# A change to a kernel

A Trainium2 kernel in raw Bass. Each change is traced through the code before it is run; then its result is given, and at the end why.

## The inputs

From the reference program:

~~~python
kernel_name = 'mk_adaln_d1_jaxref_r8_f4a0f6'
~~~

The reference program's inputs, by name, type and shape:

~~~text
L0_attn_x: float32 [2, 1024, 256]
L0_attn_Wq: float32 [256, 2048]
L0_attn_bq: float32 [2048]
L0_attn_Wk: float32 [256, 2048]
L0_attn_bk: float32 [2048]
L0_attn_Wv: float32 [256, 2048]
L0_attn_bv: float32 [2048]
L0_attn_Wo: float32 [2048, 256]
L0_attn_bo: float32 [256]
L0_ffn_wq_gate: int32 [704, 256]
L0_ffn_s_gate: float32 [704]
L0_ffn_wq_up: int32 [704, 256]
L0_ffn_s_up: float32 [704]
L0_ffn_wq_down: int32 [256, 704]
L0_ffn_s_down: float32 [256]
L0_c: float32 [2, 256]
L0_wmod: float32 [256, 1536]
~~~

## The kernel

This version passes the check below. Parts that the changes do not touch are left out, as marked.

~~~python
from contextlib import ExitStack
import numpy as np
import concourse.bass as bass
from concourse import mybir
F32 = mybir.dt.float32
F32R = mybir.dt.float32r
BF16 = mybir.dt.bfloat16
I32 = mybir.dt.int32
ALU = mybir.AluOpType
ACT = mybir.ActivationFunctionType
AX = mybir.AxisListType.X
P = 128
BATCH, SEQ, DIM = 2, 1024, 256
HEADS, DH = 16, 128
# ... lines 15 to 17 left out
KT = DIM // P
NQ = SEQ // P
NTT = TOK // P
CH = 512
NCH = TOK // CH
HM = (HID + P - 1) // P
HLAST = HID - (HM - 1) * P
FULL = HM - 1
PAIRS = HEADS // 2
UNITS = 2 * BATCH
# ... lines 28 to 30 left out
SCALE = DH ** -0.5
# ... lines 32 to 34 left out
COL_BQ, COL_BK, COL_BV = 0, HEADS, 2 * HEADS
COL_C = 3 * HEADS
COL_SG = COL_C + BATCH * KT
COL_SU = COL_SG + HM
COL_SD = COL_SU + HM
NCOLS = COL_SD + KT
SROWS = NCOLS - COL_SG
MOD_SA, MOD_CA, MOD_SB, MOD_CB, MOD_GA, MOD_GB = (KT * j for j in range(6))
LATE_PAIRS = [(which, p) for p in range(HM // 2) for which in range(2)]
DOWN_PAIRS = HM // 2
GU = 8
# ... lines 46 to 64 left out
T_UNIT = sum(T_GROUPS)
def first_group(u, step):
    here = T_GROUPS if u != ALL_UNITS - 1 else [(t + 4) // 4 for t in ORDER]
    return sum(here[:step])
# ... lines 69 to 107 stand in the diff
        make:W10- turn:3.1 turn:4.0 make:W11- scores:6 make:D1 turn:5.0 scores:7 make:D2 turn:5.1""",
    SCALAR_PLAN: """out:K0+ exp:7- turn:6.0- exp:0 out:Q0+ turn:7.0- turn:7.1- high:P0- turn:0.0 exp:1 exp:2
        high:P1- turn:1.0 turn:1.1 exp:3 turn:2.0 exp:4 gated:0 out:D0 turn:3.0
        exp:5 turn:3.1 turn:4.0 out:D1 exp:6 turn:5.0 out:D2 turn:5.1""",
    VECTOR_PLAN: """largest:3 max:0 turn:6.0- turn:7.0- turn:7.1- max:1 low:P0- max:2 turn:0.0 moments:0
        low:P1- max:3 sum:W00- turn:1.0 width:X max:4 turn:1.1 turn:2.0 sum:W01- max:5 turn:3.0 sum:W10- turn:3.1 turn:4.0
        sum:W11- max:6 max:7 turn:5.0 turn:5.1"""}
ENDING = {
    TENSOR_PLAN: """turn:6.0- turn:7.0- turn:7.1- make:P0- make:P1- xn2:0 xn2:1 make:W00- make:W01- make:W10- make:W11-
        xn2:2 xn2:3 ffn:0 ffn:1 ffn:2 ffn:3 ffn:4 ffn:5""",
    SCALAR_PLAN: """exp:7- turn:6.0- turn:7.0- turn:7.1- silu_table:0 high:P0- normal:0 normal:1 normal:2 normal:3
        normal:4 normal:5 normal:6 normal:7 high:P1- h2out:0 h2out:1 h2out:2 silu:0 h2out:3 silu:1 gu:0 silu:2 gu:1 silu:3 gu:2
# ... lines 120 to 128 stand in the diff
    plan = last.get(u, {}).get(plan, plan)
    for token in plan.split():
        what, name = token.rstrip("+-").split(":")
        v = u + {"+": 1, "-": -1}.get(token[-1], 0)
        if what == "split":
            which = "QKVO".index(name)
            n = v // UNITS + (which != WO)
            if v % UNITS == (0 if which == WO else 2) and n < PAIRS and v < ALL_UNITS:
                out.append((what, which, n))
        elif name[0] in "LDXB":
            kind = {"L": "late", "D": "down", "X": "width", "B": "bias"}[name[0]]
            out.append((what, v, (kind, int(name[1:] or 0))))
        elif what in ("float", "largest", "moments", "newton", "normal", "ffn", "silu", "gu", "xn", "xout", "xlow",
                      "gates", "bias", "gated", "xn2", "h2out", "silu_table", "mods"):
            out.append((what, v, (int(name),)))
        elif name[0] in "KQ":
# ... lines 145 to 148 left out
        elif what in ("side", "back"):
# ... lines 150 to 165 left out
FIRST_QK = [("qk", 0, 1, 0), ("qk", 0, 0, 0), ("qk", 0, 1, 1), ("qk", 0, 0, 1)]
FIRST_V = [("v", 0, 0), ("v", 0, 1)]
BEFORE_LOOP = FIRST_QK + FIRST_V + [piece for what, _, piece in unit_plan(TENSOR_PLAN, 0) if what == "make"]
PIECES = FIRST_QK + FIRST_V + [piece for u in range(ALL_UNITS + 1) for what, _, piece in unit_plan(TENSOR_PLAN, u)
                               if what == "make"]
PIECE_AT = {piece: n for n, piece in enumerate(PIECES)}
RANK = {piece: sum(other[0] == piece[0] for other in PIECES[:n]) for piece, n in PIECE_AT.items()}
PER_PASS = {"qk": 4 * UNITS, "v": 2 * UNITS, "pv": 2 * UNITS, "wo": 4 * UNITS, "gate": 0, "bias": 0, "late": 0, "down": 0, "width": 0}
PIECES_PER_PASS = sum(PER_PASS.values())
class Span:
# ... lines 176 to 180 left out
    def count(self, n, per_round):
        return n if self.i is None else self.i * per_round + (n - per_round)
    def pieces(self, piece):
        return self.count(PIECE_AT[piece] + 1, PIECES_PER_PASS)
    def rank(self, piece, more=0):
        return self.count(RANK[piece] + more, PER_PASS[piece[0]])
    def bank(self, piece):
        return PIECE_AT[piece] % 2
    def before(self, piece):
        n = PIECE_AT[piece]
        return PIECES[n - 2] if n >= 2 else None
    def tiles(self, u, step):
        return self.count(u * NQ + step, TILES)
    def passes(self, n):
# ... lines 195 to 200 stand in the diff
        return self.count((u + 1) * each, UNITS * each)
def unit_batch(u):
    return u // 2 % BATCH
def build(nc, x, wq, bq, wk, bk, wv, bv, wo, bo, wq_gate, s_gate, wq_up, s_up, wq_down, s_down, c, wmod,
          cos, sin, out):
    with ExitStack() as ctx:
        def sem(name):
            return ctx.enter_context(nc.semaphore(name))
        base = (nc.sbuf_base + 31) // 32 * 32
        KB = 1024
        A_HTH, A_HTL, A_Y = 0, 16 * KB, 32 * KB
        A_QK, A_V, A_PT = 48 * KB, 80 * KB, 112 * KB
        A_W, A_ROPE, A_RAW, A_P, A_SMALL = 148 * KB, 172 * KB, 188 * KB, 194 * KB, 194 * KB + 512 * P_BLOCKS
# ... lines 214 to 216 left out
        def at(name, offset, shape, dt):
            return nc.alloc_sbuf_tensor_at(name, shape, dt, offset=base + offset)
# ... lines 219 to 221 left out
            small_at[0] += (size + 31) // 32 * 32
            return t
        hT_hi = at("hT_hi", A_HTH, [P, KT, TOK], F32R)
        hT_lo = at("hT_lo", A_HTL, [P, KT, TOK], F32R)
# ... lines 226 to 231 stand in the diff
        pT_lo = at("pT_lo", A_PT + 18 * KB, [P, NQ + 1, CH], F32R)
        w_hi = at("w_hi", A_W, [P, 3, KT, 2 * DH], F32R)
        w_lo = at("w_lo", A_W + 6 * KB, [P, 3, KT, 2 * DH], F32R)
        wo_hi = at("wo_hi", A_WO, [P, 2, DIM], F32R)
        wo_lo = at("wo_lo", A_WO + 2 * KB, [P, 2, DIM], F32R)
        o_hi = at("o_hi", A_O, [P, 2, CH], F32R)
        o_lo = at("o_lo", A_O + 4 * KB, [P, 2, CH], F32R)
        cos_sb = at("cos_sb", A_ROPE, [P, SEQ], F32)
        sin_sb = at("sin_sb", A_ROPE + 4 * KB, [P, SEQ], F32)
        straight = at("straight", A_ROPE + 8 * KB, [P, 2, CH], F32)
        swapped = at("swapped", A_ROPE + 12 * KB, [P, 2, CH], F32)
# ... lines 243 to 250 left out
        cols = small("cols", [P, NCOLS], F32)
        bq_s = small("bq_s", [P, HEADS], F32)
# ... lines 253 to 310 left out
        largest = small("largest", [P, 7], F32)
# ... lines 312 to 318 left out
        ps_r = ctx.enter_context(nc.psum_tensor("ps_r", [P, 2, CH], F32))
# ... lines 320 to 330 left out
        raw_ready = [sem(f"raw_{x}_ready") for x in ("wq", "wk", "wv", "wo")]
# ... lines 332 to 337 left out
        mod_ready = sem("mod_ready")
# ... lines 339 to 349 left out
        w_hi_ready = [sem(f"{x}_hi_ready") for x in ("wq", "wk", "wv", "wo")]
        w_ready = [sem(f"{x}_ready") for x in ("wq", "wk", "wv", "wo")]
        scores_ready = sem("scores_ready")
        max_ready = sem("max_ready")
        exp_ready = sem("exp_ready")
# ... lines 355 to 360 stand in the diff
        side_hi_ready = {t: sem(f"side_hi_ready{t}") for t in SIDE}
        side_ready = {t: sem(f"side_ready{t}") for t in SIDE}
        piece_made = sem("piece_made")
        y_added = sem("y_added")
        straight_ready = sem("straight_ready")
        swapped_ready = [sem(f"swapped_ready{n}") for n in range(2)]
        first_swapped = [sem(f"first_swapped{n}") for n in range(4)]
        rotated = sem("rotated")
        qk_sum = sem("qk_sum")
        qk_hi_ready = sem("qk_hi_ready")
        qk_ready = sem("qk_ready")
# ... lines 372 to 416 left out
        w_buffers = [(w_raw[:, j, :, :], w_hi[:, j, :, :], w_lo[:, j, :, :]) for j in range(3)]
# ... lines 418 to 428 left out
        def rope_buffers(piece):
            return (straight_b, swapped_b) if piece in FIRST_QK[2:] else (straight, swapped)
# ... lines 431 to 454 left out
        def _(sp):
            def load_w(j, n):
# ... lines 457 to 460 left out
                sp.dma_start(w_buffers[j][0], src).then_inc(raw_ready[j], 16)
            def load_x(n):
                sp.dma_start(x_in[:, 4 * n:4 * n + 4, :], x_t[:, 4 * n:4 * n + 4, :]).then_inc(x_ready[n], 16)
            def load_mod(j, part, done):
                sp.dma_start(wmod_a[:, :, j, :], wmod_t[:, :, part, :]).then_inc(done, 16)
            sp.dma_start(c_rows[:, :], c.rearrange("b (k p) -> (b k) p", p=P)).then_inc(c_ready, 16)
# ... lines 467 to 477 left out
            sp.dma_start(cos_sb[:, :], cos).then_inc(tables_ready, 16)
            sp.dma_start(sin_sb[:, :], sin).then_inc(tables_ready, 16)
# ... lines 480 to 482 left out
            for j, part in enumerate((2, 5)):
                sp.dma_start(wmod_g[:, :, j, :], wmod_t[:, :, part, :]).then_inc(wmod_b_ready, 16)
            sp.wait_ge(zeroed, 1)
            for src, r0 in ((s_gate, 0), (s_up, HM)):
                sp.dma_start(s_rows[r0:r0 + HM - 1, :], src[0:(HM - 1) * P].rearrange("(m p) -> m p", p=P))\
                    .then_inc(s_rows_ready, 16)
                sp.dma_start(s_rows[r0 + HM - 1:r0 + HM, 0:HLAST],
                             src[(HM - 1) * P:HID].rearrange("(a p) -> a p", a=1)).then_inc(s_rows_ready, 16)
            sp.dma_start(s_rows[2 * HM:SROWS, :], s_down.rearrange("(k p) -> k p", p=P)).then_inc(s_rows_ready, 16)
            def swap_halves(ps, piece):
# ... lines 493 to 498 stand in the diff
                        .then_inc(first_swapped[RANK[piece]] if piece in FIRST_QK else swapped_ready[q], 16)
            def move_squares(ps, u, step):
                t = ORDER[step]
                sp.wait_ge(squares_ready, ps.sides(u, step, 1))
                sp.dma_start(side_out[SIDE.index(t)], squares[:, 0:(t + 1) * P]).then_inc(side_written[t], 16)
            def move_back(ps, u, step):
                t = ORDER[step]
                sp.wait_ge(side_written[t], ps.units_done(u, 16))
                dst = side_p[SIDE_SLOT[t]][:, 0:(t + 1) * P].rearrange("p (i f) -> p i f", i=P // SQUARE)
                src = side_out[SIDE.index(t)].rearrange("(i p) (j f) -> j p i f", p=SQUARE, j=P // SQUARE)
                for j in range(P // SQUARE):
                    sp.dma_start(dst[j * SQUARE:j * SQUARE + SQUARE, :, :], src[j]).then_inc(side_landed[t], 16)
            def run(ps):
                for u in ps.units:
# ... lines 513 to 520 left out
                    if n < PAIRS and u % UNITS == 1:
                        for j, shared in ((WK, WK), (WQ, WQ), (WV, WO)):
                            sp.wait_ge(w_ready[shared], ps.passes(n))
                            load_w(j, ps.passes(n))
                    if n < PAIRS and u % UNITS == 2:
                        sp.wait_ge(w_ready[WV], ps.passes(n + 1))
# ... lines 527 to 531 left out
            sp.dma_start(wo_all[:, :, :], wo_t).then_inc(wo_all_ready, 16)
            sp.wait_ge(w_ready[WV], 1)
# ... lines 534 to 537 left out
            sp.wait_ge(piece_made, PIECE_AT[("qk", ALL_UNITS - 3, 0, 1)] + 1)
            for n, src in enumerate((wq_gate, wq_up)):
                sp.dma_start(int_main[n][:, :, :], src[0:4 * P, :].rearrange("(m p) d -> p m d", p=P))\
                    .then_inc(ints_ready[n], 16)
                sp.dma_start(int_rest[:, n, 0, :], src[4 * P:5 * P, :]).then_inc(ints_ready[2], 16)
                sp.dma_start(int_rest[0:HLAST, n, 1, :], src[5 * P:HID, :]).then_inc(ints_ready[2], 16)
            run(Span(ALL_UNITS - 3, ALL_UNITS - 2))
            for j in range(4):
                sp.wait_ge(w_ready[j], PAIRS)
            down_src = wq_down.rearrange("(k p) h -> p k h", p=P)
            sp.dma_start(int_down[:, :, 0:HID], down_src).then_inc(ints_ready[3], 16)
            sp.dma_start(int_down[:, :, HID:HM * P], down_src[:, :, FULL * P:HID]).then_inc(ints_ready[3], 16)
            run(Span(ALL_UNITS - 2, ALL_UNITS - 1))
            def load_x2(n):
                sp.dma_start(x2[:, 4 * n:4 * n + 4, :], x_t[:, 4 * n:4 * n + 4, :]).then_inc(x2_in_ready[n], 16)
            sp.wait_ge(scores_ready, (ALL_UNITS - 1) * NQ)
            load_x2(0)
            load_x2(1)
            sp.wait_ge(scores_ready, ALL_UNITS * NQ)
            load_x2(2)
            load_x2(3)
            for first, size in OUT_TILES:
                sp.wait_ge(out_ready, first + size)
                sp.dma_start(out_t[:, first:first + size, :], y[:, first:first + size, :]).then_inc(stored, 16)
            sp.wait_ge(stored, 16 * len(OUT_TILES))
        @block.gpsimd
        def _(pool):
            pool.memset(s_rows[:, :], 0.0).then_inc(zeroed, 1)
            pool.memset(largest[:, :], 0.0).then_inc(largest_cleared, 1)
# ... lines 567 to 569 left out
            pool.affine_select(out=ident[:, :], in_=ident[:, :], compare_op=ALU.not_equal, fill=1.0, base=0,
                               pattern=[[-1, P]], channel_multiplier=1).then_inc(consts_ready, 1)
            pool.affine_select(out=mask_wide[:, SEQ - P:SEQ], in_=mask_wide[:, SEQ - P:SEQ], compare_op=ALU.is_ge,
                               fill=MASKED, base=0, pattern=[[-1, P]], channel_multiplier=1).then_inc(mask_ready, 1)
# ... lines 574 to 594 stand in the diff
                    pool.wait_ge(hT_ready, GROUPS4)
                pool.wait_ge(side_hi_ready[t], ps.units_done(u))
                pool.tensor_tensor(turned_at(t, 0, t + 1)(pT_lo).rearrange("p k (i c) -> p k i c", c=SQUARE), from_squares(side_p[SIDE_SLOT[t]], t)[:, t::-1, :, :],
                                   turned_at(t, 0, t + 1)(pT_hi).bitcast(F32).rearrange("p k (i c) -> p k i c", c=SQUARE),
                                   ALU.subtract).then_inc(side_ready[t], 1)
            w_low(WK, 0)
            w_low(WQ, 0)
            w_low(WV, 0)
            pool.wait_ge(tables_ready, 32)
            for n, piece in enumerate(FIRST_QK):
                buf = rope_buffers(piece)[1][:, n % 2, :]
                pool.wait_ge(first_swapped[n], 32)
                pool.tensor_tensor(buf, buf, sin_sb[:, piece[3] * CH:piece[3] * CH + CH], ALU.mult).then_inc(rotated, 1)
            def run(ps):
                for what, x, piece in ps.work(POOL_PLAN):
                    if what == "rotate":
                        rotate(ps, piece)
                    elif what == "low":
                        qk_low(ps, piece)
                    elif what == "side":
# ... lines 615 to 628 left out
            def add_rows(n, chain):
# ... lines 630 to 632 left out
                pool.tensor_tensor(x2[part], x2[part], y[part], ALU.add).then_inc(x2_ready, 1)
            def gate_wo():
                hi, lo = wo_hi[:, 1, :], wo_lo[:, 1, :]
                pool.wait_ge(piece_made, PIECE_AT[("wo", ALL_UNITS - 3, 1, 1)] + 1)
                pool.tensor_tensor(gated[:, :], hi.bitcast(F32), lo.bitcast(F32), ALU.add).then_inc(pool_chain, 1)
                pool.wait_ge(pool_chain, 5)
                pool.tensor_tensor(gated[:, :], gated[:, :], g_row[0][:, 1, :], ALU.mult).then_inc(gated_ready, 1)
            def gate_wo_low():
                pool.wait_ge(gated_hi_ready, 1)
                pool.tensor_tensor(wo_lo[:, 1, :], gated[:, :], wo_hi[:, 1, :].bitcast(F32), ALU.subtract).then_inc(wo_gated, 1)
# ... lines 643 to 658 left out
            def h2_low(n):
                pool.wait_ge(h2_hi_ready, n + 1)
                part = (slice(None), n % KT, slice(n // KT * CH, n // KT * CH + CH))
                pool.tensor_tensor(hT_lo[part], h2_at(n), hT_hi[part].bitcast(F32), ALU.subtract).then_inc(h2_ready, 1)
# ... lines 663 to 676 left out
            for n in range(NCH * HM - 2):
# ... lines 678 to 683 left out
                low = gu_lo[:, n % GU, :]
                if size == HLAST:
                    low = gu_hi[HLAST:P, n % GU, :]
                    pool.wait_ge(gu_split, n)
                pool.tensor_tensor(low, gu_at(n, size), gu_hi[0:size, n % GU, :].bitcast(F32), ALU.subtract)\
                    .then_inc(gu_split, 1)
                if size == HLAST:
                    pool.wait_ge(gu_split, n + 1)
        @block.scalar
# ... lines 693 to 710 stand in the diff
                                     ps_r[:, ps.bank(piece), :].rearrange("p (b n) -> p b n", b=BATCH), ACT.Copy)\
                    .then_inc(g_ready, 1)
            def qk_high(ps, piece):
# ... lines 714 to 720 stand in the diff
                nc.scalar.activation(v_hi[:, pb % BATCH, 2 * j:2 * j + 2, :],
                                     ps_r[:, ps.bank(piece), :].rearrange("p (t n) -> p t n", t=2),
                                     ACT.Copy).then_inc(v_hi_ready, 1)
            def o_high(ps, piece):
                act.wait_ge(piece_made, ps.pieces(piece))
                nc.scalar.activation(o_hi[:, piece[2], :], ps_r[:, ps.bank(piece), :], ACT.Copy).then_inc(o_hi_ready, 1)
            def col_out(first, size, n, src):
                act.wait_ge(cols_turned, n)
                nc.scalar.activation(cols[:, first:first + size], src[:, 0:size], ACT.Copy).then_inc(cols_ready, 1)
            def mod_out(n, src):
                first, last = ((MOD_SA, MOD_SB), (MOD_SB, MOD_GB + KT))[n]
                nc.scalar.activation(mod[:, first:last, :], src[:, 0:(last - first) * BATCH].rearrange("p (j b) -> p j b", b=BATCH),
                                     ACT.Copy).then_inc(mod_ready, 1)
# ... lines 734 to 745 left out
            def h_out(n):
# ... lines 747 to 752 left out
                nc.scalar.activation(hT_hi[:, k, n // KT * CH:n // KT * CH + CH], src, ACT.Identity, bias=shift,
                                     scale=gain).then_inc(hhi_ready, 1)
            col_out(COL_C, BATCH * KT, 1, ps_s[:, 0, COLS_BANK[0]:SEQ])
            act.wait_ge(cols_ready, 1)
            nc.scalar.activation(tanh_c[:, :], cols[:, COL_C:COL_SG], ACT.Tanh, scale=0.5).then_inc(tanh_ready, 1)
# ... lines 758 to 833 left out
            def down_out(ps, piece):
                n, bank = piece[1], ps.bank(piece)
# ... lines 836 to 838 left out
            def normal(t):
                act.wait_ge(rstd2_ready, t // 8 + 1)
                nc.scalar.activation(xn2[t // 4][:, t % 4, :], x2[:, t, :], ACT.Identity, bias=shift_x2[:, t:t + 1],
                                     scale=rstd[:, t:t + 1]).then_inc(xn2_ready, 1)
            def h2_parts(n, src):
# ... lines 844 to 846 left out
                nc.scalar.activation(hT_hi[:, k, n // KT * CH:n // KT * CH + CH], src, ACT.Identity, bias=shift,
                                     scale=gain).then_inc(h2_hi_ready, 1)
# ... lines 849 to 853 left out
            def gate_silu(n):
# ... lines 855 to 859 left out
                nc.scalar.activation(silu_g[0:size, n % 2, :], ps_s[0:size, n % 2, 0:CH], ACT.Silu,
                                     scale=cols[0:size, COL_SG + m:COL_SG + m + 1])\
# ... lines 862 to 926 left out
        def _(dve):
# ... lines 928 to 943 left out
            def spreads(last, tiles):
# ... lines 945 to 949 left out
                nc.vector.tensor_scalar(var[:, part], mv[:, part, 1], EPS, None, ALU.add).then_inc(var_ready, 1)
# ... lines 951 to 967 left out
            nc.vector.tensor_scalar(silu_c[:, :], silu_c[:, :], 0.5, None, ALU.mult).then_inc(silu_ready, 1)
            norm(x_in, lambda t: xn[:, t, :], range(NTT // 2), lambda n: dve.wait_ge(x_ready[n], 16), xn_ready)
            def gains(n):
                part = (slice(None), slice((MOD_CA, MOD_CB)[n], (MOD_CA, MOD_CB)[n] + KT), slice(None))
                dve.wait_ge(mod_ready, n + 1)
                nc.vector.tensor_scalar(mod[part], mod[part], 1.0, None, ALU.add).then_inc(gain_ready, 1)
            gains(0)
            dve.wait_ge(cols_ready, 2)
            nc.vector.tensor_scalar(bq_s[:, :], cols[:, COL_BQ:COL_BQ + HEADS], SCALE, None, ALU.mult).then_inc(bq_ready, 1)
            def h_low(n):
                dve.wait_ge(hhi_ready, n + 1)
                part = (slice(None), n % KT, slice(n // KT * CH, n // KT * CH + CH))
                nc.vector.tensor_tensor(hT_lo[part], h32[:, n % 4, :], hT_hi[part].bitcast(F32), ALU.subtract)\
                    .then_inc(hT_ready, 1)
            late = slice(NTT // 2, NTT)
            for n in range(GROUPS4 // 2):
                if n in (0, 2):
                    dve.wait_ge(x_ready[2 + n // 2], 16)
                    for t in range(NTT // 2 + 2 * n, NTT // 2 + 2 * n + 4):
                        last = nc.vector.bn_stats(bn[:, t, :], x_in[:, t, :])
# ... lines 988 to 990 left out
            nc.vector.scalar_tensor_tensor(shift_x2[:, late], mv[:, late, 0], -1.0, rstd[:, late], ALU.mult, ALU.mult)\
                .then_inc(shift_ready, 1)
            def qk_add(ps, piece):
                q = RANK[piece] % 2
# ... lines 995 to 1000 stand in the diff
                part = (slice(None), pb % BATCH, slice(2 * j, 2 * j + 2), slice(None))
                nc.vector.tensor_tensor(v_lo[part], ps_r[:, ps.bank(piece), :].rearrange("p (t n) -> p t n", t=2),
                                        v_hi[part].bitcast(F32), ALU.subtract).then_inc(v_ready, 1)
            def o_low(ps, piece):
                chunk = piece[2]
                dve.wait_ge(o_hi_ready, ps.rank(piece, 1))
                nc.vector.tensor_tensor(o_lo[:, chunk, :], ps_r[:, ps.bank(piece), :], o_hi[:, chunk, :].bitcast(F32),
                                        ALU.subtract).then_inc(o_ready, 1)
            def cosine(n):
                buf = rope_buffers(FIRST_QK[n])[0][:, n % 2, :]
                dve.wait_ge(first_swapped[n], 32)
                link(nc.vector.tensor_tensor(buf, buf, cos_sb[:, FIRST_QK[n][3] * CH:FIRST_QK[n][3] * CH + CH], ALU.mult))
            def first_low(n):
                _, unit, which, chunk = FIRST_QK[n]
                dve.wait_ge(qk_hi_ready, n + 1)
                hi, lo = qk_at(unit % 2, which, chunk * CH, CH)
                nc.vector.tensor_tensor(lo, rope_buffers(FIRST_QK[n])[0][:, n % 2, :], hi.bitcast(F32), ALU.subtract)\
                    .then_inc(qk_ready, 1)
# ... lines 1019 to 1037 left out
            def bias_row(ps, piece):
                dve.wait_ge(piece_made, ps.pieces(piece))
# ... lines 1040 to 1046 left out
            def gate_columns():
                gains(1)
                dve.wait_ge(cols_ready, 3)
                gates, scaled = mod[:, MOD_GA:MOD_GB + KT, :], mod[:, MOD_GB:MOD_GB + KT, :]
# ... lines 1051 to 1054 left out
                nc.vector.tensor_tensor(scaled, scaled, cols[:, COL_SD:COL_SD + KT, None].broadcast_to([P, KT, BATCH]),
                                        ALU.mult).then_inc(gates_ready, 1)
# ... lines 1057 to 1079 left out
            def wo_add(ps, piece):
                _, u, chunk, j = piece
# ... lines 1082 to 1088 left out
                total = y
                if u == ALL_UNITS - 1:
                    dve.wait_ge(x2_ready, 3 + chunk)
                    total = x2
# ... lines 1093 to 1133 left out
            def weights_max(which):
# ... lines 1135 to 1143 left out
                else:
                    link(nc.vector.tensor_reduce(largest[:, 6:7], f_down[:, :, :].rearrange("p k h -> p (k h)"), AX, ALU.max,
                                                 apply_absolute_value=True))
                    nc.vector.tensor_reduce(largest_of[:, :], largest[:, :], AX, ALU.max).then_inc(largest_ready, 1)
            def weights_width(ps, piece):
                dve.wait_ge(piece_made, ps.pieces(piece))
# ... lines 1150 to 1164 left out
            def do(ps, what, x, piece):
# ... lines 1166 to 1178 left out
                    weights_width(ps, piece)
                elif what == "ffn":
                    gate_times_up(*piece)
                elif what == "xlow":
                    h_low(*piece)
# ... lines 1184 to 1190 stand in the diff
            run(Span(0, 1))
            with dve.Fori(0, LAST) as i:
                run(Span(1, 1 + UNITS, i))
            run(Span(1 + LAST * UNITS, ALL_UNITS + 1))
            def finish(first, size, src):
                part = (slice(None), slice(first, first + size), slice(None))
                link(nc.vector.tensor_tensor(src, src, g_row[1][:, first // NQ, None, :].broadcast_to([P, size, DIM]), ALU.mult))
                ins = nc.vector.tensor_tensor(y[part], src, x2[part], ALU.add)
# ... lines 1199 to 1210 left out
            nc.vector.tensor_tensor(gu_lo[:, (last - 1) % GU, :], gu_at(last - 1, P),
                                    gu_hi[:, (last - 1) % GU, :].bitcast(F32), ALU.subtract).then_inc(gu_split, 1)
            dve.wait_ge(gu_hi_ready, last + 1)
            dve.wait_ge(gu_split, last)
            nc.vector.tensor_tensor(gu_hi[HLAST:P, last % GU, :], gu_at(last, HLAST),
                                    gu_hi[0:HLAST, last % GU, :].bitcast(F32), ALU.subtract).then_inc(gu_split, 1)
# ... lines 1217 to 1220 left out
        def _(pe):
# ... lines 1222 to 1230 left out
                    return nc.tensor.matmul(out, slo, mhi, start=False, stop=last)
                return nc.tensor.matmul(out, shi, mlo, start=False, stop=last)
            def wait_bank(ps, piece):
                old = ps.before(piece)
                if old is None:
# ... lines 1236 to 1241 stand in the diff
                    pe.wait_ge(o_ready, ps.rank(old, 1))
                elif old[0] == "gate":
                    pe.wait_ge(g_ready, ps.rank(old, 1))
                elif old[0] == "late":
                    pe.wait_ge(late_full, old[1] + 1)
                elif old[0] == "down":
                    pe.wait_ge(down_full, old[1] + 1)
                elif old[0] == "width":
                    pe.wait_ge(wide_ready, 1)
                elif old[0] == "bias":
                    pe.wait_ge(attn_bias_ready, old[1] + 1)
                else:
                    pe.wait_ge(y_added, ps.rank(old, 2))
# ... lines 1255 to 1258 left out
            def make(ps, piece):
                wait_bank(ps, piece)
                dst = ps_r[:, ps.bank(piece), :]
                if piece[0] == "qk":
                    _, u, which, chunk = piece
                    if u % UNITS == 0 and chunk == 0:
                        pe.wait_ge(w_ready[which], ps.passes(u // UNITS + 1))
# ... lines 1266 to 1268 left out
                elif piece[0] == "v":
                    _, pb, j = piece
                    if pb == 1:
                        pe.wait_ge(hT_ready, GROUPS4 // 2 + KT * (j // 2 + 1))
                    if pb % BATCH == 0 and j == 0:
                        pe.wait_ge(w_ready[WV], ps.passes(pb // BATCH + 1))
# ... lines 1275 to 1279 left out
                elif piece[0] == "pv":
                    _, u, chunk = piece
                    b, d0 = unit_batch(u), u % 2 * DH
                    if u % 2 == 0 and chunk == 0:
                        pe.wait_ge(v_ready, ps.rank(("v", u // 2, 3), 1))
# ... lines 1285 to 1304 left out
                elif piece[0] == "down":
                    pe.wait_ge(wf_ready[3], 1)
                    for m in (2 * piece[1], 2 * piece[1] + 1):
                        for k in range(KT):
                            at_ = m % 2 * DIM + k * P
# ... lines 1310 to 1326 left out
                else:
                    _, u, chunk, j = piece
# ... lines 1329 to 1340 left out
            def scores(ps, u, step):
# ... lines 1342 to 1354 left out
            def turn(ps, u, step, j):
# ... lines 1356 to 1359 left out
                bank = (first_group(u, step) + j) % 2
# ... lines 1361 to 1364 left out
                for k in range(k0, k1):
                    at_ = (k if t < 4 else k0 + k1 - 1 - k) - k0
# ... lines 1367 to 1372 left out
            def modulation(n, dst):
                for j in ((0, 1), (2, 3, 4, 5))[n]:
                    for k in range(KT):
                        for kk in range(KT):
                            at_ = (KT * (j - 2 * n) + k) * BATCH
# ... lines 1378 to 1461 left out
            def down_part(out, t, chunk, m, wide_weights):
                slot, at_ = (chunk * HM + m) % GU, t * P
                hi, lo = gu_hi[:, slot, at_:at_ + P], gu_lo[:, slot, at_:at_ + P]
# ... lines 1465 to 1495 left out
            def gate_up_part(dst, chunk, k, weights, wide_weights):
                hi, lo = h_at(k, chunk * CH, CH)
# ... lines 1498 to 1533 left out
def rotary_tables():
    inv_freq = np.float32(1.0) / (10000.0 ** (np.arange(0, DH, 2) / DH)).astype(np.float32)
    freqs = np.arange(SEQ, dtype=np.float32)[None, :] * inv_freq[:, None]
    cos = np.cos(freqs.astype(np.float64)).astype(np.float32)
# ... lines 1538 to 1542 left out
def kernel(**inputs):
# ... lines 1544 to 1547 left out
    cos, sin = rotary_tables()
# ... lines 1549 to 1556 left out
~~~

## The check

Each version is built for the chip and then run in the instruction-level simulator with its race detector on. The run must end, and the outputs must be finite and agree with the reference within bounds. A version can fail by a data race, a semaphore race, a deadlock, NaN or inf, wrong values, a read of memory that it has not written, or a refusal by the build. The simulator fills memory that was never written with NaN and refuses most reads of bytes that still belong to an earlier tile. The race detector takes semaphore waits and drains, with what follows from them, as order. Queue order serves between TensorE's matmuls and transposes, except in the row-tile case below; on another engine it does not order a compute instruction's write after an earlier compute instruction's read, whatever the distance. It also counts as data races, when nothing orders them, two engines on one PSUM bank and 32-partition quadrant, reads included; two matmuls from different row tiles of one tiling mode into one bank and quadrant; and two Pool instructions in which different Q7 cores both read or both write the same 16 partitions, the cores being counted from each operand's start partition. A wait on an engine's compute instruction covers its earlier compute instructions. Most reads of SBUF or PSUM bytes last written under another tensor's name are refused, padding included.

## Change 1, to the kernel above

~~~diff
--- before.py
+++ after.py
@@ -69,39 +69,37 @@
 T_TOTAL = (ALL_UNITS - 1) * T_UNIT + first_group(ALL_UNITS - 1, NQ)
 WQ, WK, WV, WO = range(4)
 TENSOR_PLAN = """make:K0+ make:Q0+ scores:0 turn:6.0- turn:7.0- scores:1 scores:2 turn:7.1- make:P0- turn:0.0
-        make:P1- scores:3 make:W00- make:K1+ scores:4 make:W01- turn:2.0 make:Q1+
-        make:W10- scores:5 make:W11- make:V0 turn:4.0 scores:6 make:V1 turn:5.0 scores:7
-        turn:5.1"""
-SCALAR_PLAN = """out:K0+ exp:7- turn:6.0- exp:0 split:V out:Q0+ turn:7.0- turn:7.1- high:P0- turn:0.0 exp:1 exp:2
-        high:P1- high:K0+ high:Q0+ exp:3 out:K1+ split:K turn:2.0 exp:4 out:Q1+
-        split:Q side:1 exp:5 turn:4.0 high:V0 high:K1+ high:V1 turn:5.0 exp:6 split:O side:3 turn:5.1 high:Q1+"""
-VECTOR_PLAN = """max:0 turn:6.0- turn:7.0- turn:7.1- max:1 low:P0- add:K0+ max:2 side:1 turn:0.0 add:Q0+ low:P1- max:3
-        sum:W00- max:4 sum:W01- turn:2.0 sum:W10- side:3 max:5 sum:W11- add:K1+
-        turn:4.0 max:6 low:V0 add:Q1+ low:V1 max:7 turn:5.0 turn:5.1"""
-POOL_PLAN = """rotate:K0+ split:V rotate:Q0+ low:K0+ low:Q0+ rotate:K1+ split:K rotate:Q1+ split:Q low:K1+ side:1 low:Q1+
-        side:3 split:O"""
-SYNC_PLAN = """swap:K0+ swap:Q0+ side:1 back:1 swap:K1+ swap:Q1+ side:3 back:3"""
+        make:K1+ scores:3 make:Q1+ scores:4 make:P1- make:W00- turn:2.0 scores:5 make:W01- make:W10- turn:4.0 make:V0
+        scores:6 make:W11- make:V1 turn:5.0 scores:7 turn:5.1"""
+SCALAR_PLAN = """out:K0+ exp:7- out:Q0+ turn:6.0- exp:0 turn:7.0- turn:7.1- split:V exp:1 exp:2 high:P0- turn:0.0
+        high:K0+ out:K1+ high:Q0+ out:Q1+ exp:3 split:K exp:4 split:Q high:K1+ high:P1- turn:2.0 high:Q1+
+        side:1 exp:5 turn:4.0 high:V0 side:3 exp:6 split:O high:V1 turn:5.0 turn:5.1"""
+VECTOR_PLAN = """cos:K0+ cos:Q0+ max:0 turn:6.0- max:1 turn:7.0- max:2 turn:7.1- low:P0- side:1 turn:0.0 cos:K1+ max:3
+        cos:Q1+ max:4 side:3 low:P1- sum:W00- turn:2.0 max:5 sum:W01- sum:W10- turn:4.0 low:V0 max:6 sum:W11- low:V1
+        max:7 turn:5.0 turn:5.1"""
+POOL_PLAN = """rotate:K0+ rotate:Q0+ low:K0+ low:Q0+ split:V rotate:K1+ rotate:Q1+ split:K low:K1+ low:Q1+ side:1
+        split:Q side:3 split:O"""
+SYNC_PLAN = """swap:K0+ swap:Q0+ side:1 swap:K1+ swap:Q1+ back:1 side:3 back:3"""
 PLANS_0 = {
     TENSOR_PLAN: """make:P0- make:P1- mods:1 scores:0 xn:4 make:K0+ xn:5 scores:1 make:Q0+ xn:6 xn:7 scores:2 scores:3
         make:B0 turn:0.0 make:B1 scores:4 make:K1+ turn:2.0 scores:5 make:Q1+ make:V0
         turn:4.0 scores:6 make:V1 turn:5.0 scores:7 turn:5.1""",
     SCALAR_PLAN: """exp:0 out:K0+ xout:4 xout:5 exp:1 out:Q0+ xout:6 xout:7 exp:2 turn:0.0 exp:3 high:K0+ high:Q0+
         side:1 exp:4 out:K1+ turn:2.0 out:Q1+ exp:5 turn:4.0 high:V0 high:V1 high:K1+ turn:5.0 exp:6 split:O side:3 turn:5.1 high:Q1+""",
-    VECTOR_PLAN: """max:0 max:1 xlow:4 xlow:5 max:2 side:1 max:3 add:K0+ xlow:6 xlow:7 turn:0.0 sum:B0 add:Q0+ sum:B1
-        max:4 gates:0 turn:2.0 side:3 max:5
-        turn:4.0 max:6 low:V0 add:K1+ low:V1 max:7 turn:5.0 add:Q1+ turn:5.1""",
-    POOL_PLAN: """rotate:K0+ rotate:Q0+ low:K0+ low:Q0+ rotate:K1+ rotate:Q1+ low:K1+ side:1 low:Q1+ side:3 bias:0 split:O"""}
+    VECTOR_PLAN: """max:0 cos:K0+ max:1 xlow:4 cos:Q0+ xlow:5 max:2 side:1 max:3 xlow:6 xlow:7 turn:0.0 sum:B0 sum:B1
+        max:4 gates:0 cos:K1+ turn:2.0 side:3 max:5 cos:Q1+
+        turn:4.0 max:6 low:V0 low:V1 max:7 turn:5.0 turn:5.1""",
+    POOL_PLAN: """rotate:K0+ rotate:Q0+ low:K0+ low:Q0+ rotate:K1+ rotate:Q1+ low:K1+ low:Q1+ side:1 side:3 bias:0 split:O"""}
 PLANS_30 = {
     TENSOR_PLAN: """make:K0+ make:Q0+ scores:0 turn:6.0- turn:7.0- scores:1 scores:2 turn:7.1- make:P0- turn:0.0
-        make:P1- scores:3 make:W00- make:K1+ scores:4 make:W01- turn:2.0 make:Q1+
-        make:W10- scores:5 make:W11- make:L0 make:L1 turn:4.0 scores:6 make:L2 make:L3 turn:5.0 scores:7
-        make:L4 turn:5.1 make:L5""",
-    SCALAR_PLAN: """out:K0+ exp:7- turn:6.0- exp:0 out:Q0+ turn:7.0- turn:7.1- float:3 high:P0- turn:0.0 exp:1 exp:2
-        high:P1- high:K0+ high:Q0+ exp:3 out:K1+ turn:2.0 exp:4 out:Q1+
-        side:1 exp:5 out:L0 turn:4.0 out:L1 high:K1+ out:L2 turn:5.0 out:L3 exp:6 side:3 turn:5.1 out:L4 high:Q1+ out:L5""",
-    VECTOR_PLAN: """largest:0 max:0 turn:6.0- turn:7.0- turn:7.1- max:1 low:P0- add:K0+ max:2 side:1 turn:0.0 add:Q0+ largest:1
-        low:P1- max:3 sum:W00- max:4 sum:W01- turn:2.0 sum:W10- side:3 max:5 sum:W11- add:K1+
-        turn:4.0 max:6 largest:2 add:Q1+ max:7 turn:5.0 turn:5.1"""}
+        make:K1+ scores:3 make:Q1+ scores:4 make:P1- make:W00- turn:2.0 scores:5 make:W01- make:W10- turn:4.0 make:L0 make:W11-
+        make:L1 scores:6 make:L2 make:L3 turn:5.0 scores:7 make:L4 turn:5.1 make:L5""",
+    SCALAR_PLAN: """out:K0+ exp:7- out:Q0+ turn:6.0- exp:0 turn:7.0- turn:7.1- float:3 exp:1 exp:2 high:P0- turn:0.0
+        high:K0+ out:K1+ high:Q0+ out:Q1+ exp:3 exp:4 high:K1+ high:P1- turn:2.0 high:Q1+
+        side:1 exp:5 turn:4.0 out:L0 out:L1 out:L2 turn:5.0 out:L3 exp:6 side:3 turn:5.1 out:L4 out:L5""",
+    VECTOR_PLAN: """cos:K0+ cos:Q0+ largest:0 max:0 turn:6.0- max:1 turn:7.0- max:2 turn:7.1- low:P0- side:1 turn:0.0 cos:K1+ max:3
+        cos:Q1+ max:4 side:3 low:P1- sum:W00- turn:2.0 max:5 sum:W01- sum:W10- largest:1 turn:4.0 max:6 sum:W11- largest:2 max:7
+        turn:5.0 turn:5.1"""}
 PLANS_31 = {
     TENSOR_PLAN: """make:K0+ make:Q0+ scores:0 turn:6.0- turn:7.0- scores:1 scores:2 turn:7.1- make:P0- turn:0.0
         make:P1- scores:3 turn:1.0 make:W00- make:X scores:4 turn:1.1 turn:2.0 make:W01- scores:5 make:D0 turn:3.0
@@ -120,9 +118,9 @@
         silu:4 gu:3 silu:5 gu:4""",
     VECTOR_PLAN: """turn:6.0- turn:7.0- turn:7.1- moments:1 newton:0 low:P0- low:P1- sum:W00- sum:W01-
         sum:W10- sum:W11- moments:2 ffn:0 ffn:1 moments:3 ffn:2 newton:2 ffn:3 ffn:4 ffn:5"""}
-UNIT_29 = {SCALAR_PLAN: """out:K0+ exp:7- turn:6.0- exp:0 out:Q0+ turn:7.0- turn:7.1- high:P0- turn:0.0 exp:1 float:0 exp:2
-        high:P1- high:K0+ high:Q0+ exp:3 float:1 out:K1+ turn:2.0 exp:4 out:Q1+ float:2
-        side:1 exp:5 turn:4.0 high:V0 high:K1+ high:V1 turn:5.0 exp:6 side:3 turn:5.1 high:Q1+"""}
+UNIT_29 = {SCALAR_PLAN: """out:K0+ exp:7- out:Q0+ turn:6.0- exp:0 turn:7.0- turn:7.1- exp:1 exp:2 high:P0- turn:0.0
+        high:K0+ out:K1+ high:Q0+ out:Q1+ exp:3 float:0 exp:4 high:K1+ high:P1- turn:2.0 float:1 high:Q1+
+        side:1 exp:5 turn:4.0 high:V0 float:2 side:3 exp:6 high:V1 turn:5.0 turn:5.1"""}
 def unit_plan(plan, u):
     out = []
     last = {0: PLANS_0, ALL_UNITS - 3: UNIT_29, ALL_UNITS - 2: PLANS_30, ALL_UNITS - 1: PLANS_31, ALL_UNITS: ENDING}
@@ -195,6 +193,10 @@
         return self.count(n, 1)
     def groups(self, u, step, more=0):
         return self.count(u * T_UNIT + first_group(u, step) + more, UNITS * T_UNIT)
+    def swaps(self, piece, earlier=0):
+        return self.count((RANK[piece] - 4 - earlier) // 2 * 32 + 32, PER_PASS["qk"] // 2 * 32)
+    def cosines(self, piece):
+        return self.count(RANK[piece] - 3, PER_PASS["qk"])
     def sides(self, u, step, more=0):
         return self.count(u * N_SIDE + sum(s < step for s in SIDE_STEPS) + more, UNITS * N_SIDE)
     def units_done(self, u, each=1):
@@ -226,6 +228,7 @@
         y = at("y", A_Y, [P, NTT, DIM], F32)
         qk_hi = at("qk_hi", A_QK, [P, 2, 2, SEQ], F32R)
         qk_lo = at("qk_lo", A_QK + 16 * KB, [P, 2, 2, SEQ], F32R)
+        qk_cos = at("qk_cos", A_QK + 16 * KB, [P, 2, 2, SEQ], F32)
         v_hi = at("v_hi", A_V, [P, BATCH, NQ, 2 * DH], F32R)
         v_lo = at("v_lo", A_V + 16 * KB, [P, BATCH, NQ, 2 * DH], F32R)
         pT_hi = at("pT_hi", A_PT, [P, NQ + 1, CH], F32R)
@@ -355,6 +358,7 @@
         turned = sem("turned")
         pT_hi_ready = sem("pT_hi_ready")
         pT_ready = sem("pT_ready")
+        cos_ready = sem("cos_ready")
         squares_ready = sem("squares_ready")
         side_written = {t: sem(f"side_written{t}") for t in SIDE}
         side_landed = {t: sem(f"side_landed{t}") for t in SIDE}
@@ -493,6 +497,9 @@
                 q = RANK[piece] % 2
                 src, dst = rope_buffers(piece)
                 sp.wait_ge(straight_ready, ps.rank(piece, 1))
+                if RANK[piece] >= 6:
+                    sp.nop(nofuse=True)
+                    sp.wait_ge(qk_ready, ps.rank(piece, -1))
                 half = DH // 2
                 for a, b in ((0, half), (half, 0)):
                     sp.dma_start(dst[a:a + half, q, :], src[b:b + half, q, :])\
@@ -574,21 +581,24 @@
             def w_low(j, n):
                 raw, hi, lo = w_buffers[j]
                 pool.wait_ge(w_hi_ready[j], n + 1)
-                pool.tensor_tensor(lo, raw, hi.bitcast(F32), ALU.subtract).then_inc(w_ready[j], 1)
+                if j == WQ:
+                    pool.scalar_tensor_tensor(lo, raw, SCALE, hi.bitcast(F32), ALU.mult, ALU.subtract).then_inc(w_ready[j], 1)
+                else:
+                    pool.tensor_tensor(lo, raw, hi.bitcast(F32), ALU.subtract).then_inc(w_ready[j], 1)
             def rotate(ps, piece):
-                q, chunk = RANK[piece] % 2, piece[3]
-                pool.wait_ge(swapped_ready[q], ps.count((RANK[piece] - 4) // 2 * 32 + 32, PER_PASS["qk"] // 2 * 32))
-                cs = slice(chunk * CH, chunk * CH + CH)
-                pool.tensor_tensor(swapped[:, q, :], swapped[:, q, :], sin_sb[:, cs], ALU.mult)
-                pool.tensor_tensor(straight[:, q, :], straight[:, q, :], cos_sb[:, cs], ALU.mult).then_inc(rotated, 1)
+                _, unit, which, chunk = piece
+                q = RANK[piece] % 2
+                pool.wait_ge(swapped_ready[q], ps.swaps(piece))
+                at_ = slice(chunk * CH, chunk * CH + CH)
+                pool.tensor_tensor(swapped[:, q, :], swapped[:, q, :], sin_sb[:, at_], ALU.mult).then_inc(rotated, 1)
+                pool.wait_ge(cos_ready, ps.cosines(piece))
+                pool.wait_ge(rotated, ps.rank(piece, 1))
+                pool.tensor_tensor(swapped[:, q, :], swapped[:, q, :], qk_cos[:, unit % 2, which, at_], ALU.add).then_inc(qk_sum, 1)
             def qk_low(ps, piece):
                 _, unit, which, chunk = piece
-                if piece == ("qk", 1, 1, 0):
-                    pool.wait_ge(mod_ready, 2)
                 pool.wait_ge(qk_hi_ready, ps.rank(piece, 1))
                 hi, lo = qk_at(unit % 2, which, chunk * CH, CH)
-                pool.tensor_tensor(lo, rope_buffers(piece)[0][:, RANK[piece] % 2, :], hi.bitcast(F32), ALU.subtract)\
-                    .then_inc(qk_ready, 1)
+                pool.tensor_tensor(lo, swapped[:, RANK[piece] % 2, :], hi.bitcast(F32), ALU.subtract).then_inc(qk_ready, 1)
             def side_low(ps, u, step):
                 t = ORDER[step]
                 if u == 0:
@@ -693,18 +703,20 @@
         def _(act):
             def w_high(j):
                 raw, hi, _ = w_buffers[j]
-                nc.scalar.activation(hi, raw, ACT.Copy).then_inc(w_hi_ready[j], 1)
+                nc.scalar.activation(hi, raw, ACT.Copy, scale=SCALE if j == WQ else 1.0).then_inc(w_hi_ready[j], 1)
             def qk_out(ps, piece):
                 _, unit, which, _ = piece
                 q = RANK[piece] % 2
                 act.wait_ge(piece_made, ps.pieces(piece))
-                if RANK[piece] >= 4:
+                if RANK[piece] >= 6:
+                    act.wait_ge(swapped_ready[q], ps.swaps(piece, 2))
+                elif RANK[piece] >= 4:
                     act.wait_ge(qk_ready, ps.rank(piece, -1))
                 act.nop(nofuse=True)
                 head = ps.count(unit // UNITS * 2 + unit % 2, 2)
                 bias = (bq_s if which == 0 else cols[:, COL_BK:COL_BK + HEADS])[:, bass.ds(head, 1)]
-                nc.scalar.activation(rope_buffers(piece)[0][:, q, :], ps_r[:, ps.bank(piece), :], ACT.Identity, bias=bias,
-                                     scale=SCALE if which == 0 else 1.0).then_inc(straight_ready, 1)
+                nc.scalar.activation(rope_buffers(piece)[0][:, q, :], ps_r[:, ps.bank(piece), :], ACT.Identity, bias=bias)\
+                    .then_inc(straight_ready, 1)
             def gate_out(ps, piece):
                 act.wait_ge(piece_made, ps.pieces(piece))
                 nc.scalar.activation(g_row[piece[1]][:, :, :],
@@ -714,7 +726,8 @@
                 _, unit, which, chunk = piece
                 act.wait_ge(qk_sum, ps.rank(piece, 1))
                 hi, _ = qk_at(unit % 2, which, chunk * CH, CH)
-                nc.scalar.activation(hi, rope_buffers(piece)[0][:, RANK[piece] % 2, :], ACT.Copy).then_inc(qk_hi_ready, 1)
+                total = rope_buffers(piece)[0] if piece in FIRST_QK else swapped
+                nc.scalar.activation(hi, total[:, RANK[piece] % 2, :], ACT.Copy).then_inc(qk_hi_ready, 1)
             def v_high(ps, piece):
                 _, pb, j = piece
                 act.wait_ge(piece_made, ps.pieces(piece))
@@ -995,6 +1008,17 @@
                 here, there = rope_buffers(piece)
                 dve.wait_ge(rotated, ps.rank(piece, 1))
                 nc.vector.tensor_tensor(here[:, q, :], here[:, q, :], there[:, q, :], ALU.add).then_inc(qk_sum, 1)
+            def qk_cosine(ps, piece):
+                _, unit, which, chunk = piece
+                if unit == 1:
+                    dve.wait_ge(mod_ready, 2)
+                dve.wait_ge(piece_made, ps.pieces(piece))
+                dve.nop(nofuse=True)
+                head = ps.count(unit // UNITS * 2 + unit % 2, 2)
+                bias = (bq_s if which == 0 else cols[:, COL_BK:COL_BK + HEADS])[:, bass.ds(head, 1)]
+                at_ = slice(chunk * CH, chunk * CH + CH)
+                nc.vector.scalar_tensor_tensor(qk_cos[:, unit % 2, which, at_], ps_r[:, ps.bank(piece), :], bias, cos_sb[:, at_],
+                                               ALU.add, ALU.mult).then_inc(cos_ready, 1)
             def v_low(ps, piece):
                 _, pb, j = piece
                 dve.wait_ge(v_hi_ready, ps.rank(piece, 1))
@@ -1184,7 +1208,7 @@
                 elif what == "gates":
                     gate_columns()
                 else:
-                    {"qk": qk_add, "v": v_low, "pv": o_low, "wo": wo_add, "bias": bias_row}[piece[0]](ps, piece)
+                    {"qk": qk_cosine, "v": v_low, "pv": o_low, "wo": wo_add, "bias": bias_row}[piece[0]](ps, piece)
             def run(ps):
                 for work in ps.work(VECTOR_PLAN):
                     do(ps, *work)
@@ -1236,6 +1260,8 @@
                     return
                 if old[0] == "qk":
                     pe.wait_ge(straight_ready, ps.rank(old, 1))
+                    if old not in FIRST_QK:
+                        pe.wait_ge(cos_ready, ps.cosines(old))
                 elif old[0] == "v":
                     pe.wait_ge(v_ready, ps.rank(old, 1))
                 elif old[0] == "pv":
~~~

### Trace

1. The diff, in order.
- Default plans: PE make order becomes K0 Q0 P0- K1 Q1 P1- W00- W01- W10- V0 W11- V1. `add` tokens become `cos`, and other orders shift.
- PLANS_0: only the DVE and Pool lists change. PLANS_30 and UNIT_29 change like the default ones.
- `swaps` and `cosines` are new counts; `cos_ready` is a new semaphore.
- `qk_cos` is a new F32 name over the bytes of `qk_lo`.
- `swap_halves` waits on `qk_ready` from rank 6.
- `w_low` and `w_high` fold SCALE into WQ.
- `rotate` multiplies by sine, then adds `qk_cos` and increments `qk_sum`. `qk_low` and `qk_high` read `swapped`.
- `qk_out` waits on the swap DMAs and drops its scale.
- `qk_cosine` on DVE reads `ps_r`. `wait_bank` adds `cos_ready` for an old qk piece.

2. Scale. Does Q keep its factor? `w_high` writes f32r(SCALE*raw), `w_low` writes SCALE*raw minus that, and `bq_s` is already scaled by `tensor_scalar(..., SCALE, ...)`. The product plus the bias therefore carries SCALE once. The FIRST_QK pieces use the same weights and the same `qk_out`. This closes.

3. Swap counts. Rank 4 (q=0) gives 32, rank 5 (q=1) gives 32 and rank 6 gives 64. `swaps(piece, 2)` at rank 6 gives 0//2*32+32 = 32, which is the DMA pair of rank 4 that read `straight[:,0]`. A pass adds 16//2*32 = 256 to each q, matching 8 pieces of 32. So `straight` is rewritten only after its readers finish. The DMA destination `swapped[:,0]` at rank 6 needs the rank 4 users done: `qk_ready` ≥ 6-1 = 5 is the low of rank 4 on Pool, which itself waited for the ACT high. This closes.

4. `qk_cos` against `qk_lo`. Who last wrote the bytes at each read? For unit 2 (slot 0), DVE writes `qk_cos` after `piece_made` for K0+. PE issues that piece in unit 1, after all scores of unit 0, so the readers of `qk_lo` slot 0 are covered. Pool waits on `cos_ready`, adds and increments `qk_sum`; ACT waits on it and raises `qk_hi_ready`; Pool waits on that before it writes `qk_lo`. The write after the read on Pool is thus ordered by a semaphore chain, and scores read `qk_lo` under its own name once it has been rewritten. This is sound.

5. Semaphores and Pool chaining. The sine product increments `rotated`, and the add waits for `rotated` ≥ rank+1, so the read after write is covered. `cosines` is rank-3: 1 for rank 4, plus 16 per pass, in the order K0 Q0 K1 Q1 on all queues. `qk_sum` gets 4 increments from DVE and then Pool's; Pool's first one follows `cos_ready` ≥ 1, a later DVE instruction than the first adds if those are issued before the plan (their call sites are left out). Nothing decisive shows against it.

6. Operands. `scalar_tensor_tensor` on DVE has one PSUM tensor input (`ps_r`), one SBUF tensor input and a [P,1] pointer, all starting at partition 0. That is legal by the Trainium skill's PSUM page, which allows VectorE one tensor input from PSUM. Pool operands are all in SBUF.

7. Banks of `ps_r`, inside a unit. `bank` is PIECE_AT % 2 and `before` is PIECES[n-2]. K1's old piece is Q0 and P0's is K0: both wait for `straight_ready` and `cos_ready`, covering the ACT and DVE readers. P1's old piece is K1. V0's old piece is W01, W11's is W10, V1's is V0. Each unit of the loop body holds 12 pieces, so parity repeats.

8. Banks of `ps_r`, across the loop edge. Units 1 to 4 form the body of `Fori(0, LAST)`; with 32 units and 1+LAST*UNITS reaching the tail, LAST is 7. The body is emitted once, from the names of units 5 to 8. The first make of the body's first unit is K0+, named ("qk", 6, 1, 0). Which piece does `before` name? Unit 4's list ends V0 W11- V1, so PIECES[n-2] is unit 4's W11-. The emitted wait is `pe.wait_ge(y_added, ps.rank(old, 2))`, advanced by 16 per pass.

9. First trip: unit 0 really did end V0, V1, so V0 held the bank, but the wait, `y_added` ≥ 1, does not name V0's readers. Second trip (unit 5): unit 4 ended V0, W11-, V1. Two pieces before K0+ is W11-, not V0. The wait names that W11-. Before the change the unit ended W10- W11- V0 V1, which matched unit 0; the reordering breaks that match.

10. Is W11's reader ordered? It is `wo_add` on DVE, reading `ps_r` in that bank. The DVE order is `turn:4.0 low:V0 max:6 sum:W11- low:V1 max:7 turn:5.0 turn:5.1`, so `v_ready` for V0 arrives before `sum:W11-`. After make W11, PE issues V1 (old piece V0, again before the sum), turn:5.0, scores:7 and turn:5.1. By the group banks, turn:5.0 follows turn:2.0 and turn:5.1 follows turn:4.0, both evacuated earlier on DVE. scores:7 reuses the half of score 5, whose max and exp also come earlier. The bodies of `scores` and `turn` are left out, but no dependence named by their buffers reaches the sum. K0+ for piece unit 6 has 6 % 4 ≠ 0, so no weight wait is taken. `y_added` is awaited by PE at this point, in the bank wait, so W11's sum is ordered.

11. Yet at the first trip the K0+ matmuls may write the bank while DVE `v_low` still reads V0, on the same quadrants. Nothing orders those two. Body units 2 to 4, the later trips and the tail starting at unit 29 take their true predecessor, W11, so only the first trip is exposed.

12. Deadlock. PE issues scores:6 before W11, and DVE has max:6 before `sum:W11-`. ACT has out:Q0+ before turn:6.0-, which PE makes later. SP's side:1 needs DVE's side:1, which follows `low:P0-`, and PE makes P0 before K1. No cycle appears.

13. Weighing. The alias and the counts hold. The loop edge leaves a PSUM bank whose reader is unordered against the next matmul at the first trip, on every schedule as far as ordering goes. A race detector should report that before any value is compared. The residual doubt is an unseen wait in `turn` or `scores`. The forecast is a data race.

Verdict before the run: it fails with a data race (chance of passing: 8 in 100).

### Result

The version was refused by the build.

~~~text
ValueError: I-570: Engine Pool is invalid for TensorScalarPtr instruction. Must be DVE. A scalar_tensor_tensor runs only on the Vector engine (DVE), and the compiler refuses the program. Use nc.vector.scalar_tensor_tensor
  line 1580, in kernel: build(nc, *args, out)
  line 570, in build: @block.gpsimd
  line 611, in _: w_low(WQ, 0)
  line 585, in w_low: pool.scalar_tensor_tensor(lo, raw, SCALE, hi.bitcast(F32), ALU.mult, ALU.subtract).then_inc(w_ready[j], 1)
~~~

## Trying a fix

I-570 names the Pool engine: `scalar_tensor_tensor` runs only on DVE. Line 611 is `w_low(WQ, 0)`, line 585 the new branch `if j == WQ:` in `w_low`. Step 6 checked that Pool's operands are in SBUF, but not the instruction's engine. The other new `scalar_tensor_tensor`, in `qk_cosine`, is on DVE. Pool must form `SCALE*raw` and subtract `hi`, with a wait between. `raw` is free to overwrite: `w_hi_ready` follows ACT's read, and the reload waits for `w_ready`. A Pool `tensor_tensor` with a broadcast constant uses an instruction already present; moving the work to DVE would need plan tokens and left-out dispatch. Steps 8 to 11 show a hidden second fault: on the first trip the looped K0 waits for W11 although V0 held its bank. The unit must again end in V0, V1, so the default plan makes W11 before V0.

~~~diff
--- before.py
+++ after.py
@@ -70,6 +70,6 @@
 WQ, WK, WV, WO = range(4)
 TENSOR_PLAN = """make:K0+ make:Q0+ scores:0 turn:6.0- turn:7.0- scores:1 scores:2 turn:7.1- make:P0- turn:0.0
-        make:K1+ scores:3 make:Q1+ scores:4 make:P1- make:W00- turn:2.0 scores:5 make:W01- make:W10- turn:4.0 make:V0
-        scores:6 make:W11- make:V1 turn:5.0 scores:7 turn:5.1"""
+        make:K1+ scores:3 make:Q1+ scores:4 make:P1- make:W00- turn:2.0 scores:5 make:W01- make:W10- turn:4.0 make:W11-
+        make:V0 scores:6 make:V1 turn:5.0 scores:7 turn:5.1"""
 SCALAR_PLAN = """out:K0+ exp:7- out:Q0+ turn:6.0- exp:0 turn:7.0- turn:7.1- split:V exp:1 exp:2 high:P0- turn:0.0
         high:K0+ out:K1+ high:Q0+ out:Q1+ exp:3 split:K exp:4 split:Q high:K1+ high:P1- turn:2.0 high:Q1+
@@ -252,5 +252,5 @@
         ident = small("ident", [P, P], F32)
         mask_wide = small("mask_wide", [P, SEQ], BF16)
-        cols = small("cols", [P, NCOLS], F32)
+        cols = small("cols", [P, NCOLS + 1], F32)
         bq_s = small("bq_s", [P, HEADS], F32)
         tanh_c = small("tanh_c", [P, BATCH * KT], F32)
@@ -360,4 +360,5 @@
         pT_ready = sem("pT_ready")
         cos_ready = sem("cos_ready")
+        wq_scaled = sem("wq_scaled")
         squares_ready = sem("squares_ready")
         side_written = {t: sem(f"side_written{t}") for t in SIDE}
@@ -572,4 +573,5 @@
             pool.memset(s_rows[:, :], 0.0).then_inc(zeroed, 1)
             pool.memset(largest[:, :], 0.0).then_inc(largest_cleared, 1)
+            pool.memset(cols[:, NCOLS:NCOLS + 1], SCALE).then_inc(wq_scaled, 1)
             pool.memset(ident[:, :], 0.0).then_inc(pool_chain, 1)
             pool.memset(mask_wide[:, :], 0.0).then_inc(pool_chain, 1)
@@ -583,7 +585,9 @@
                 pool.wait_ge(w_hi_ready[j], n + 1)
                 if j == WQ:
-                    pool.scalar_tensor_tensor(lo, raw, SCALE, hi.bitcast(F32), ALU.mult, ALU.subtract).then_inc(w_ready[j], 1)
-                else:
-                    pool.tensor_tensor(lo, raw, hi.bitcast(F32), ALU.subtract).then_inc(w_ready[j], 1)
+                    pool.wait_ge(wq_scaled, n + 1)
+                    pool.tensor_tensor(raw, raw, cols[:, NCOLS:NCOLS + 1, None].broadcast_to([P, KT, 2 * DH]), ALU.mult)\
+                        .then_inc(wq_scaled, 1)
+                    pool.wait_ge(wq_scaled, n + 2)
+                pool.tensor_tensor(lo, raw, hi.bitcast(F32), ALU.subtract).then_inc(w_ready[j], 1)
             def rotate(ps, piece):
                 _, unit, which, chunk = piece
~~~

Pool now issues only `memset` and `tensor_tensor` here. The constant raises `wq_scaled` to 1, and the product of round n raises it to n+2. The added column takes `cols` from likely 264 to 268 bytes, within the same 288-byte slot. V1 now waits for W11's sum, which needs only scores:6 and V0, both issued earlier, so no cycle appears. Risks are the double broadcast, the Pool's rounding, and a further race in left-out code. Chance of passing: 66 in 100.

The patched version failed with a data race.

~~~text
PsumBankConflict: PSUM bank conflict (core 0): DVE READ(ps_r) and the earlier Activation READ(ps_r) both use PSUM bank 6, partitions 0-31, and nothing orders them: the earlier instruction is Activation instruction #41 and engine DVE is only synchronized with Activation instructions through #37. Two engines may not access one 2048-byte PSUM bank within the same 32-partition quadrant at the same time, reads included and whether or not their bytes overlap (here partitions 0-127 on Activation and 0-127 on DVE): the bank is one single-ported RAM per partition and the hardware does not arbitrate. On trn2 the NEFF runs to completion and NRT reports TRAINIUM_NC_ERROR_TYPE_PSUM_COLLISION (NRT_EXEC_COMPLETED_WITH_ERR, code 1004), a colliding read can return corrupted data and a colliding Activation or DVE write is mostly dropped; measured for every pairing of a PE write, an Activation read or write and a DVE read or write in one block, clean across quadrants and across banks. Order the two with a semaphore wait, or put them on different banks. (neuron-cc's scheduler fences such pairs, in a pas
~~~

### A second try, on top of the first

The first fault is gone: the build now accepts the Pool code, and another fault that it hid shows. The printed message, cut at its end, names bank 6, DVE reading `ps_r` and Activation's read #41, while DVE is synchronized only through #37. The new `qk_cosine` waits for `piece_made`, exactly as `qk_out` does, and both read the piece's whole bank. Two engines may not read one bank and quadrant unordered. DVE must wait for `straight_ready` of that piece, which follows `piece_made`; in all plans ACT's `out` needs no later DVE step. Reversing the order would stall ACT. The plans hide a likely deadlock too: unit 0's ACT runs `side:1` before `out:K1+`, but the new SP plan puts `back:1` after `swap:K1+`, which needs `out:K1+`. `back:1` returns before that swap.

~~~diff
--- before.py
+++ after.py
@@ -80,5 +80,5 @@
 POOL_PLAN = """rotate:K0+ rotate:Q0+ low:K0+ low:Q0+ split:V rotate:K1+ rotate:Q1+ split:K low:K1+ low:Q1+ side:1
         split:Q side:3 split:O"""
-SYNC_PLAN = """swap:K0+ swap:Q0+ side:1 swap:K1+ swap:Q1+ back:1 side:3 back:3"""
+SYNC_PLAN = """swap:K0+ swap:Q0+ side:1 back:1 swap:K1+ swap:Q1+ side:3 back:3"""
 PLANS_0 = {
     TENSOR_PLAN: """make:P0- make:P1- mods:1 scores:0 xn:4 make:K0+ xn:5 scores:1 make:Q0+ xn:6 xn:7 scores:2 scores:3
@@ -1017,5 +1017,5 @@
                 if unit == 1:
                     dve.wait_ge(mod_ready, 2)
-                dve.wait_ge(piece_made, ps.pieces(piece))
+                dve.wait_ge(straight_ready, ps.rank(piece, 1))
                 dve.nop(nofuse=True)
                 head = ps.count(unit // UNITS * 2 + unit % 2, 2)
~~~

`straight_ready` counts the four first pieces and then K0, Q0, K1, Q1 in rank order, so rank+1 names ACT's read of the same bank. `wait_bank` still waits for both readers. The new DVE wait adds no cycle in the printed plans: each `out` stands behind exponentials whose maxima DVE has already issued. The restored SP order is the passing kernel's. Left-out waits, the reordered side buffers and further races remain the risk. Chance of passing: 64 in 100.

The patched version passed the check.

The pass, in the simulator and not on a chip, confirms the Pool product and the `straight_ready` wait. The two patches together cure the refusal and the bank conflict. They give up the fused Pool instruction, the make of W11- between V0 and V1, the two engines' unordered reads and the late `back:1`. No run tested the reordered V0 and W11- or `back:1` alone; the first rests partly on the unprinted bodies of `scores` and `turn`, the second on a left-out wait. An explicit wait in `wait_bank` could replace the reordering.

## Why change 1 failed

The engine decides the first fault: the build accepts a `scalar_tensor_tensor` only on the Vector engine, whatever its shapes, bytes and semaphore values. Before the change `w_low` used plain `tensor_tensor`, because SCALE was applied in `qk_out`.

For the second, the check's rule on PSUM banks counts reads too. Before the change only ACT read a `qk` piece's bank in `ps_r`; DVE and Pool took the result from SBUF.

On a chip. The build refuses this version, so no program exists and nothing reaches a chip.

The trace in hindsight. Step 6 is where it went wrong. It checked the DVE `scalar_tensor_tensor` and then closed Pool with "Pool operands are all in SBUF". That tested memory only. Step 2 had followed the scaled `w_low` for its arithmetic without asking which engine issued it.

Step 7 is incomplete. It asked whether PE waits for both readers of a `qk` bank, but not whether the readers wait for each other. The second run reported exactly that pair.

The fault of steps 8 to 11 looks sound, but no run showed it: the patched version reordered the makes before any run could reach it. Step 12's "No cycle appears" overlooks unit 0. There the scalar plan has `side:1` before `out:K1+` and `out:Q1+`, while the new `SYNC_PLAN` has their swaps before `back:1`. If ACT's `side:1` waits in left-out lines for what `back:1` lands, neither queue can go on. That deadlock is likely, not shown. The build refusal comes before all of these.

To carry over. When a change swaps an instruction for a fused form on some engine, check that this engine supports that operation, separately from where its operands live, and do so before tracing races. When it adds a reader on another engine to a PSUM bank and quadrant, order the two readers with each other, not only with the next writer.
